# A change to a kernel

A Trainium2 kernel in raw Bass. Each change is traced through the code before it is run; then its result is given, and at the end why.

## The inputs

From the reference program:

~~~python
kernel_name = 'mk_xattn_ffn_d1_seqx_r4_1e1269'
~~~

The reference program's inputs, by name, type and shape:

~~~text
x: float32 [4, 512, 512]
ctx_512: float32 [4, 512, 128]
L0_xattn_W0: float32 [8, 128, 64]
L0_xattn_a_self0: float32 [8, 64]
L0_xattn_a_neigh0: float32 [8, 64]
L0_xattn_b0: float32 [8, 64]
L0_xattn_W1: float32 [8, 512, 64]
L0_xattn_a_self1: float32 [8, 64]
L0_xattn_a_neigh1: float32 [8, 64]
L0_xattn_b1: float32 [8, 64]
L0_ffn_gate_up_proj: float32 [4, 512, 1024]
L0_ffn_down_proj: float32 [4, 512, 512]
~~~

## The kernel

This version passes the check below. Parts that the changes do not touch are left out, as marked.

~~~python
from contextlib import ExitStack
import concourse.bass as bass
from concourse import mybir
F32 = mybir.dt.float32
F32R = mybir.dt.float32r
BF16 = mybir.dt.bfloat16
I32 = mybir.dt.int32
U32 = mybir.dt.uint32
ALU = mybir.AluOpType
ACT = mybir.ActivationFunctionType
AX = mybir.AxisListType
RMAX = bass.bass_isa.ReduceOp.max
RSUM = bass.bass_isa.ReduceOp.add
P = 128
RING = 9
HEXP = 4
YB = 3
WARM = 8
HI, LO = 0, 1
TERMS = ((HI, HI), (HI, LO), (LO, HI))
LN_EPS = 1e-5
MASK = 1e10
ROUNDINGS = 2.0 ** -20
UNDERFLOW = 110.0
GENERAL_SIGNALS = (
# ... lines 26 to 34 left out
    def __init__(self, nc, gen, sems, bank, dram, sizes):
        self.nc, self.t, self.s, self.bank, self.dram = nc, gen, sems, bank, dram
        self.B, self.N, self.D, self.F_IN, self.H, self.FO, self.E, self.KC, self.DI = sizes
        self.loads = (4, self.KC + 3)
    def layer_no(self, b, layer):
        return b * 2 + layer
    def head_no(self, b, layer, h):
        return b * (2 * self.H) + h + layer * self.H
    def unit(self, b, layer, h, e):
        return b * (2 * self.H * self.E) + h * self.E + (layer * self.H * self.E + e)
    def chunk_no(self, b, layer, c):
        return b * (1 + self.KC) + layer + c
# ... lines 47 to 160 left out
            def adj(e):
                return (t["x"][:, e, :].rearrange("p (g r) -> p g r", r=E),
                        t["mask"][:, e, :, :].rearrange("p r g -> p g r"), s["adj"])
# ... lines 164 to 226 left out
            def free():
                dve.wait_ge(s["turned"], 1 + g * KC + B * (1 + KC))
# ... lines 229 to 318 left out
def build(nc, x, ctx, W0, a_self0, a_neigh0, b0, W1, a_self1, a_neigh1, b1, gate_up, down, out,
          ctx_t, W0_t, W1_t, b0_t, b1_t, gate_up_t, down_t):
    B, N, D = x.shape
    F_IN = ctx.shape[2]
    H, _, FO = W0.shape
    E = gate_up.shape[0]
    KC = D // P
    DI = down.shape[1]
# ... lines 327 to 331 left out
    y_table = [nc.dram_tensor(f"y_table{b}", [N, D], F32).ap() for b in range(B)]
    f_table = [nc.dram_tensor(f"f_table{b}", [N, 1], U32).ap() for b in range(B)]
    y_rows = [table.rearrange("(g t) d -> t g d", t=E) for table in y_table]
    f_rows = [table.rearrange("(g e) o -> g (e o)", e=E) for table in f_table]
    with ExitStack() as stack:
        def sem(name):
            return stack.enter_context(nc.semaphore(name))
        def sb_in(where):
            return lambda name, shape, dt=F32: where.enter_context(nc.sbuf_tensor(name, shape, dt))
# ... lines 341 to 346 left out
        ctxT = sb("ctxT", [P, B, N])
        W0_f = sb("W0_f", [P, D])
        after_W0 = sb("after_W0", [P, 5 * D])
        xn = sb("xn", [P, B, D])
# ... lines 351 to 356 left out
        ones = sb("ones", [P, 1])
        b0_col = sb("b0_col", [P, KC])
        b0_neg = sb("b0_neg", [P, KC])
        minus_one = sb("minus_one", [P, 1])
        top8 = sb("top8", [P, B, E, 8])
        found = sb("found", [P, B, E, 8], U32)
        f_row = sb("f_row", [P, B, E], U32)
        ff_row = sb("ff_row", [P, B, E], U32)
        xmv = sb("xmv", [P, B * E, 2])
        x2stat = sb("x2stat", [P, E, B, 6])
        x2mv = sb("x2mv", [P, E, B, 2])
        rstd = sb("rstd", [P, E, B])
        xrstd = sb("xrstd", [P, B * E])
        veps = sb("veps", [P, E, B])
        xveps = sb("xveps", [P, B * E])
        minus_half = sb("minus_half", [P, B * E])
        rowmax = sb("rowmax", [P, 4])
        allmax = sb("allmax", [P, 4])
        rowsum = sb("rowsum", [P, 1 + KC])
        allsum = sb("allsum", [P, 1 + KC])
        colsum = sb("colsum", [P, 1])
        bound = sb("bound", [P, 6])
        gap = sb("gap", [P, B * E])
        lead = sb("lead", [P, B * E])
        sure = sb("sure", [P, B * E])
        sure_n = sb("sure_n", [P, 1])
        flag = sb("flag", [1, 1], I32)
        xstat = x2stat
        hT = acts
        xnT = acts
        W1p = wide
        inner_parts = wide
        sil = hexp
        a_abs = yexp[0:H, 1, 0:4 * FO].rearrange("p (j o) -> p j o", j=4)
        main.close()
        BEFORE_WIDE = B * E * D + 4 * KC * D
        BEFORE_CTX = BEFORE_WIDE + 2 * KC * D + 4 * RING * D
        raw = ExitStack()
        sb = sb_in(raw)
        sb("raw_before", [P, BEFORE_WIDE])
        wide_raw = sb("wide_raw", [P, KC, 2, D])
        ring_raw = sb("ring_raw", [P, RING, 2, 2 * D])
        raw.close()
        first = ExitStack()
        sb = sb_in(first)
        sb("first_before", [P, BEFORE_CTX])
        first_parts = sb("first_parts", [P, 2, KC, 2, P], F32R)
        first_sil = sb("first_sil", [P, 2, D])
        first_xnT = sb("first_xnT", [P, 2, KC, 2, P], F32R)
        first.close()
        gsb = sb_in(stack)
        gen = {
            "x": gsb("gen_x", [P, E, D]),
            "mask": gsb("gen_mask", [P, E, E, P]),
            "ctx": gsb("gen_ctx", [P, E, F_IN]),
            "W": gsb("gen_W", [P, KC, D]),
            "a": gsb("gen_a", [P, 2, D]),
            "bias": gsb("gen_bias", [P, D]),
            "inT": gsb("gen_inT", [P, KC, N]),
            "feat": gsb("gen_feat", [P, E, D]),
            "prod": gsb("gen_prod", [P, D]),
            "score": gsb("gen_score", [P, 2, E, H]),
            "diag": gsb("gen_diag", [P, E, P]),
            "z": gsb("gen_z", [P, N]),
            "leaky": gsb("gen_leaky", [P, N]),
            "logit": gsb("gen_logit", [P, N]),
            "prob": gsb("gen_prob", [P, N]),
            "probT": gsb("gen_probT", [P, E, P]),
            "row": gsb("gen_row", [P, 4]),
            "att": gsb("gen_att", [P, E, D]),
            "exp": gsb("gen_exp", [P, E, D]),
            "ident": gsb("gen_ident", [P, P]),
            "ones": gsb("gen_ones", [P, P]),
            "stat": gsb("gen_stat", [P, E, 6]),
            "mv": gsb("gen_mv", [P, E, 2]),
            "veps": gsb("gen_veps", [P, E]),
            "rstd": gsb("gen_rstd", [P, E]),
            "power": gsb("gen_power", [P, E]),
            "gate_up": gsb("gen_gate_up", [P, KC, D2]),
            "down": gsb("gen_down", [P, KC, D]),
            "xn": gsb("gen_xn", [P, B, D]),
            "silu": gsb("gen_silu", [P, D]),
            "inner": gsb("gen_inner", [P, KC, B * P]),
        }
        bank = [stack.enter_context(nc.psum_tensor(f"bank{i}", [P, 512], F32)) for i in range(8)]
        Z_BANK = (0, 1, 2, 3, 4, 5, 6, 1, 4, 7, 6, 0, 4, 6, 3, 7)
        Y_BANK = (7, 0, 2, 3, 5, 1, 2, 3, 7, 5, 0, 1, 2, 6, 5, 0)
        XN_BANK = (4, 3, 3, 3, 2, 5, 3, 4, 4, 5, 1, 2, 6, 4, 3, 0)
        GATE_BANK = (4, 7, 5, 6, 2, 5, 2, 3, 3, 2, 7, 4, 6, 3, 3, 7)
        UP_BANK = (1, 2, 0, 0, 6, 0, 6, 0, 0, 6, 2, 0, 5, 6, 0, 1)
        IN_BANK = (6, 1, 1, 3)
        DOWN_BANK = (4, 7, 1, 7, 4, 7, 5, 1, 7, 1, 4, 2, 5, 4, 6, 3)
        SURE_BANK = 0
        x_loaded = [sem(f"x_loaded{b}") for b in range(B)]
        ctx_loaded = [sem(f"ctx_loaded{b}") for b in range(B)]
        w_loaded = [sem(f"w_loaded{f}") for f in range(3)]
        b0_loaded = sem("b0_loaded")
        b0_made = sem("b0_made")
        b1_loaded = sem("b1_loaded")
        ring_loaded = [sem(f"ring_loaded{s}") for s in range(RING)]
        y_stored = [sem(f"y_stored{t}") for t in range(E)]
        f_stored = [sem(f"f_stored{b}") for b in range(B)]
        ff_loaded = [[sem(f"ff_loaded{b}_{v}") for v in range(2)] for b in range(B)]
        gathered = [[sem(f"gathered{b}_{v}") for v in range(2)] for b in range(B)]
        again_loaded = sem("again_loaded")
        out_stored = sem("out_stored")
        consts_made = sem("consts_made")
        warm_done = sem("warm_done")
        b1_made = sem("b1_made")
        w_hi = sem("w_hi")
        w_lo = sem("w_lo")
        r_hi = sem("r_hi")
        r_lo = sem("r_lo")
        r_lo_dve = sem("r_lo_dve")
        h_done = sem("h_done")
        h_exp = sem("h_exp")
        h_neg = sem("h_neg")
        h_rest = sem("h_rest")
        h_made = sem("h_made")
        h_hi = sem("h_hi")
        h_lo = sem("h_lo")
        h_lo_pool = sem("h_lo_pool")
        y_seeded = sem("y_seeded")
        y_done = sem("y_done")
        y_exp = sem("y_exp")
        y_made = sem("y_made")
        top_found = sem("top_found")
        row_found = sem("row_found")
        f_made = sem("f_made")
        xstat_made = sem("xstat_made")
        xmv_made = sem("xmv_made")
        x2stat_made = sem("x2stat_made")
        x2mv_made = sem("x2mv_made")
        rstd_made = sem("rstd_made")
        xn_made = sem("xn_made")
        xn_turned = sem("xn_turned")
        xnT_hi = sem("xnT_hi")
        xnT_lo = sem("xnT_lo")
        gate_done = sem("gate_done")
        up_done = sem("up_done")
        silu_made = sem("silu_made")
        in_made = sem("in_made")
        in_hi = sem("in_hi")
        first_in_lo = sem("first_in_lo")
        in_lo = sem("in_lo")
        in_lo_dve = sem("in_lo_dve")
        in_read = sem("in_read")
        in_turned = sem("in_turned")
        down_done = sem("down_done")
        out_made = sem("out_made")
        small_made = sem("small_made")
        all_made = sem("all_made")
        bound_step = sem("bound_step")
        sure_made = sem("sure_made")
        sure_counted = sem("sure_counted")
        flag_made = sem("flag_made")
        W1_v = W1.rearrange("h (c p) o -> p c h o", p=P)
        GU_v = gate_up.rearrange("e (k p) d -> e p k d", p=P)
        DN_v = down.rearrange("e (i p) d -> e p i d", p=P)
        FIRST_KINDS = (("G", 0), ("G", 1), ("G", 2), ("G", 3), ("D", 0), ("D", 1))
        KINDS = (("G", 0), ("G", 1), ("D", 0), ("G", 2), ("G", 3), ("D", 1))
        PER_E = len(KINDS)
        def kind_of(r):
            return (KINDS if r >= PER_E else FIRST_KINDS)[r % PER_E]
        def gu_ring(e, c):
            return PER_E * e + (KINDS if e else FIRST_KINDS).index(("G", c))
        def dn_ring(e, j):
            return PER_E * e + (KINDS if e else FIRST_KINDS).index(("D", j))
        R_LO_DVE = (1, 3, 5, 6, 7, 8, 11, 15, 19, 20, 23)
        H_LO_DVE = (0, 1, 2, 3, 9, 10, 14, 15)
        IN_LO_DVE = (4, 5, 6, 7, 8, 9, 10, 11)
        BELOW_DVE = (0, 2)
        def wait_r_lo(engine, r):
            if r in R_LO_DVE:
                engine.wait_ge(r_lo_dve, R_LO_DVE.index(r) + 1)
            else:
                engine.wait_ge(r_lo, r + 1 - sum(g < r for g in R_LO_DVE))
        def wait_h_lo(engine, n):
            if n in H_LO_DVE:
                engine.wait_ge(h_lo, H_LO_DVE.index(n) + 1)
            else:
                engine.wait_ge(h_lo_pool, n + 1 - sum(g < n for g in H_LO_DVE))
        def wait_in_lo(engine, n):
            if n in IN_LO_DVE:
                engine.wait_ge(in_lo_dve, IN_LO_DVE.index(n) + 1)
            else:
                engine.wait_ge(in_lo, n - KC + 1 - sum(g < n for g in IN_LO_DVE))
        gen_sems = {name: sem("gen_" + name) for name in GENERAL_SIGNALS}
        general = General(nc, gen, gen_sems, bank, dict(
            x=x_rows, ctx=ctx_rows, W0=W0, a_self0=a_self0, a_neigh0=a_neigh0, b0=b0, W1=W1_v, a_self1=a_self1,
            a_neigh1=a_neigh1, b1=b1, gate_up=GU_v, down=DN_v, out=out), (B, N, D, F_IN, H, FO, E, KC, DI))
        def unless_sure(engine, program):
            engine.wait_ge(flag_made, 1)
            n_sure = engine.value_load(flag[0:1, 0:1])
            with engine.If(n_sure < B * N):
                engine.wait_ge(out_stored, 16 * B * E)
                program(engine)
        def unless_sure_hinted(engine, program, mark):
            engine.wait_ge(flag_made, 1)
            n_sure = engine.value_load(flag[0:1, 0:1])
            name = f"general_{nc.next_id()}"
            engine.br_lt(n_sure, B * N, on_true=name + "_run", on_false=name + "_end").branch_hint(mark)
            with nc.body(name + "_run", valid_engines=[engine.engine]):
                engine.wait_ge(out_stored, 16 * B * E)
                program(engine)
                engine.br(name + "_end")
            nc.switch_bb(name + "_end")
        block = stack.enter_context(nc.Block(no_gpsimd_drain=True))
        @block.sync
        def _(sp):
            def load_ctx(b):
                sp.dma_start(ctxT[:, b, :], ctx_t[b]).then_inc(ctx_loaded[b], 16)
            def load_b1(_):
                sp.dma_start(b1_rows[:, :], b1_t).then_inc(b1_loaded, 16)
            def load_w(f):
                sp.dma_start(wide_raw[:, 2 * f - 2:2 * f, LO, :], W1_t[f - 1]).then_inc(w_loaded[f], 16)
            def load_x(b):
                sp.dma_start(x_sb[:, b, :, :], x_rows[b]).then_inc(x_loaded[b], 16)
            def load_r(r):
                if r >= RING:
                    e, (kind, c) = (r - RING) // PER_E, kind_of(r - RING)
                    if kind == "G":
                        sp.wait_ge(up_done, KC * e + (c + 1 if e else KC))
                    elif c == 0 and e:
                        sp.wait_ge(in_read, (KC - 1) * (e - 1) + 2)
                    else:
                        sp.wait_ge(down_done, B * (e + 1))
                kind, c = kind_of(r)
                src = gate_up_t[r // PER_E, c] if kind == "G" else down_t[r // PER_E, c]
                sp.dma_start(ring_raw[:, r % RING, LO, :], src).then_inc(ring_loaded[r % RING], 16)
            def store_y(n):
                sp.wait_ge(y_made, n + 1)
                sp.dma_start(y_rows[n // E][n % E], val[:, n % E, :]).then_inc(y_stored[n % E], 16)
            def store_f(b):
                sp.wait_ge(f_made, E * (b + 1))
                sp.dma_start(f_rows[b], f_row[:, b, :]).then_inc(f_stored[b], 16)
            def store_out(e, b):
                sp.wait_ge(out_made, B * e + b + 1)
                sp.dma_start(out_rows[b, e], x_sb[:, b, e, :]).then_inc(out_stored, 16)
            def again_ctx():
                for t in range(E):
                    sp.wait_ge(y_stored[t], 16 * B)
                sp.dma_start(val[:, :, :].rearrange("p b (t f) -> p b t f", t=E),
                             ctx_rows.rearrange("b g t f -> g b t f")).then_inc(again_loaded, 16)
            def again_w():
                sp.wait_ge(small_made, 1)
                sp.wait_ge(y_made, B * E)
                sp.dma_start(val[:, 0:2, :], W1_t[0]).then_inc(again_loaded, 16)
                sp.dma_start(val[:, 2:4, :], W1_t[1]).then_inc(again_loaded, 16)
                sp.dma_start(yexp[:, 0, :], W0_t).then_inc(again_loaded, 16)
                for j, a in enumerate((a_self0, a_neigh0, a_self1, a_neigh1)):
                    sp.dma_start(a_abs[:, j, :], a).then_inc(again_loaded, 16)
            def again_x(b):
                if b == 0:
                    sp.wait_ge(small_made, 6)
                else:
                    sp.wait_ge(xstat_made, E * b)
                sp.dma_start(val[:, :, :], x_rows[b]).then_inc(again_loaded, 16)
            load_ctx(0)
            load_w(1)
            load_b1(0)
            load_ctx(1)
            load_x(0)
            load_ctx(3)
            load_w(2)
            load_x(1)
            load_r(0)
            load_r(5)
            load_ctx(2)
            load_r(1)
            load_r(4)
            load_r(2)
            load_x(3)
            load_r(3)
            load_x(2)
            store_f(0)
            store_y(0)
            store_y(1)
            store_y(2)
            load_r(7)
            store_y(3)
            store_y(4)
            store_f(1)
            store_y(5)
            store_y(6)
            store_y(7)
            load_r(6)
            store_y(8)
            store_y(9)
            store_f(2)
            store_y(10)
            store_y(11)
            load_r(8)
            store_y(12)
            store_f(3)
            store_y(13)
            store_y(14)
            store_y(15)
            store_out(0, 0)
            again_ctx()
            load_r(9)
# ... lines 658 to 705 left out
            def r_low(r):
                pool.wait_ge(r_hi, r + 1)
                nc.gpsimd.tensor_tensor(ring[:, r % RING, LO, :], ring_raw[:, r % RING, LO, :],
                                        ring[:, r % RING, HI, :].bitcast(F32), ALU.subtract).then_inc(r_lo, 1)
            def h_low(b, c):
                n = KC * b + c
                pool.wait_ge(h_hi, n + 1)
                nc.gpsimd.tensor_tensor(hT[:, b % 2, c, LO, :], hexp[:, n % HEXP, :],
                                        hT[:, b % 2, c, HI, :].bitcast(F32), ALU.subtract).then_inc(h_lo_pool, 1)
            def follow(b, e):
                pool.wait_ge(f_stored[b], 16)
                if e >= 2:
                    pool.wait_ge(ff_loaded[b][e % 2], 16)
                nc.gpsimd.indirect_dma_start(
                    out=ff_row[:, b, e:e + 1], out_offset=None, in_=f_table[b][:, :],
                    in_offset=bass.IndirectOffsetOnAxis(ap=f_row[:, b, e:e + 1], axis=0))\
                    .then_inc(ff_loaded[b][e % 2], 16)
            def gather(b, e):
                for t in range(E):
                    pool.wait_ge(y_stored[t], 16 * (b + 1))
                pool.wait_ge(ff_loaded[b][e % 2], 16 * (e // 2 + 1))
                pool.wait_ge(row_found, E * b + e + 1)
                if e >= 2:
                    pool.wait_ge(x2stat_made, B * (e - 2) + b + 1)
                nc.gpsimd.indirect_dma_start(
                    out=x_sb[:, b, e, :], out_offset=None, in_=y_table[b][:, :],
                    in_offset=bass.IndirectOffsetOnAxis(ap=ff_row[:, b, e:e + 1], axis=0),
                    compute_op=ALU.add).then_inc(gathered[b][e % 2], 16)
            def x2_inverse(e, b):
                last = b + 1 if e == 0 else b + 2
                pool.wait_ge(x2mv_made, 2 * (B * e + last))
                nc.gpsimd.tensor_tensor(rstd[:, e, b:last], veps[:, e, b:last], minus_half[:, b:last], ALU.pow)\
                    .then_inc(rstd_made, 1)
            def inner_low(e, c):
                n = KC * e + c
                pool.wait_ge(in_hi, n + 1)
                nc.gpsimd.tensor_tensor(inner_parts[:, c, LO, :], sil[:, c, :],
                                        inner_parts[:, c, HI, :].bitcast(F32), ALU.subtract).then_inc(in_lo, 1)
            def x_inverse():
                pool.wait_ge(xmv_made, B * E + 1)
                nc.gpsimd.tensor_tensor(xrstd[:, :], xveps[:, :], minus_half[:, :], ALU.pow).then_inc(xmv_made, 1)
            def all_maxima():
                pool.wait_ge(small_made, 6)
                nc.gpsimd.partition_all_reduce(allmax[:, :], rowmax[:, :], P, RMAX).then_inc(all_made, 1)
                nc.gpsimd.partition_all_reduce(allsum[:, :], rowsum[:, :], P, RSUM).then_inc(all_made, 1)
# ... lines 751 to 765 left out
            gather(1, 0)
            h_low(3, 0)
            h_low(3, 1)
            gather(1, 1)
            gather(0, 1)
            follow(2, 0)
            x2_inverse(0, 1)
            follow(2, 1)
            follow(0, 3)
            gather(2, 0)
            gather(0, 2)
            follow(1, 2)
            r_low(4)
            x2_inverse(0, 2)
            follow(3, 0)
            follow(3, 1)
            follow(1, 3)
            gather(3, 0)
            gather(3, 1)
            gather(2, 1)
            x2_inverse(0, 3)
            gather(1, 2)
            follow(2, 2)
            x2_inverse(1, 0)
            follow(2, 3)
            follow(3, 2)
            x2_inverse(1, 2)
            gather(2, 2)
            gather(3, 2)
            x2_inverse(2, 0)
            gather(0, 3)
            gather(2, 3)
            r_low(9)
            x2_inverse(2, 2)
            gather(1, 3)
            follow(3, 3)
            r_low(10)
            gather(3, 3)
            x2_inverse(3, 0)
            r_low(12)
            r_low(13)
            r_low(14)
            r_low(16)
            r_low(17)
            x2_inverse(3, 2)
            r_low(18)
            all_maxima()
            r_low(21)
            r_low(22)
            inner_low(3, 0)
            inner_low(3, 1)
            x_inverse()
            inner_low(3, 2)
            inner_low(3, 3)
            unless_sure(pool, general.gpsimd)
        @block.scalar
        def _(act):
            def w_high(f):
                act.wait_ge(w_loaded[f], 16)
                nc.scalar.mul(W1p[:, 2 * f - 2:2 * f, HI, :], wide_raw[:, 2 * f - 2:2 * f, LO, :], -1.0)\
                    .then_inc(w_hi, 1)
            def r_high(r):
                act.wait_ge(ring_loaded[r % RING], 16 * (r // RING + 1))
                nc.scalar.copy(ring[:, r % RING, HI, :], ring_raw[:, r % RING, LO, :]).then_inc(r_hi, 1)
            def h_exp_of(b, c):
                n = KC * b + c
                act.wait_ge(h_done, n + 1)
                if n >= HEXP:
                    wait_h_lo(act, n - HEXP)
                nc.scalar.activation(hexp[:, n % HEXP, :], bank[Z_BANK[n]][:, :], ACT.Exp, bias=b0_col[:, c:c + 1])\
                    .then_inc(h_exp, 1)
            def h_below(b, c):
                n = KC * b + c
                act.wait_ge(h_exp, n + 1)
                nc.scalar.activation(hexp[:, n % HEXP, :], hexp[:, n % HEXP, :], ACT.Relu, bias=ones[:, 0:1],
                                     scale=-1.0).then_inc(h_rest, 1)
            def h_high(b, c):
                n = KC * b + c
                act.wait_ge(h_made, n + 1)
                if b >= 2:
                    act.wait_ge(y_done, E * (b - 1))
                if n in BELOW_DVE:
                    nc.scalar.mul(hT[:, b % 2, c, HI, :], hexp[:, n % HEXP, :], -1.0).then_inc(h_hi, 1)
                else:
                    nc.scalar.copy(hT[:, b % 2, c, HI, :], hexp[:, n % HEXP, :]).then_inc(h_hi, 1)
            def seed(n):
                if n == 0:
                    act.wait_ge(warm_done, WARM)
                    act.wait_ge(b1_loaded, 16)
                    nc.scalar.activation(b1_rows[:, :], b1_rows[:, :], ACT.Identity, bias=ones[:, 0:1])\
                        .then_inc(b1_made, 1)
                    act.wait_ge(b1_made, 1)
                nc.scalar.copy(bank[Y_BANK[n]][:, :], b1_rows[:, :]).then_inc(y_seeded, 1)
            def y_exp_of(n):
                act.wait_ge(y_done, n + 1)
                if n >= YB:
                    act.wait_ge(y_made, n - YB + 1)
                nc.scalar.activation(yexp[:, n % YB, :], bank[Y_BANK[n]][:, :], ACT.Exp, bias=minus_one[:, 0:1])\
                    .then_inc(y_exp, 1)
            def turned_xn(e, b):
                n = B * e + b
                act.wait_ge(xn_turned, n + 1)
                turned = bank[XN_BANK[n]][:, :].rearrange("p (k g) -> p k g", k=KC)
                if e == 0:
                    if b >= 2:
                        act.wait_ge(up_done, b - 1)
                    nc.scalar.copy(first_xnT[:, b % 2, :, HI, :], turned).then_inc(xnT_hi, 1)
                else:
                    if e == 1:
                        act.wait_ge(y_done, E * (B - 1))
                    if e == 2:
                        act.wait_ge(y_done, E * B)
                    if e == 3:
                        act.wait_ge(up_done, 2 * KC)
                    nc.scalar.copy(xnT[:, (e - 1) % 2, :, HI, b * P:(b + 1) * P], turned).then_inc(xnT_hi, 1)
            def first_silu(b):
                act.wait_ge(gate_done, b + 1)
                if b == 1:
                    act.wait_ge(h_done, KC * B)
                if b >= 2:
                    act.wait_ge(in_turned, b - 1)
                nc.scalar.activation(first_sil[:, 1 - b % 2, :], bank[GATE_BANK[b]][:, :], ACT.Silu)\
                    .then_inc(silu_made, 1)
            def first_inner_high(b):
                act.wait_ge(in_turned, b + 1)
                if b == 0:
                    act.wait_ge(h_done, KC * B)
                if b >= 2:
                    act.wait_ge(down_done, b - 1)
                nc.scalar.copy(first_parts[:, b % 2, :, HI, :],
                               bank[IN_BANK[b]][:, :].rearrange("p (c g) -> p c g", c=KC)).then_inc(in_hi, 1)
            def silu_of(e, c):
                n = KC * e + c
                act.wait_ge(gate_done, n + 1)
                if e > 1:
                    wait_in_lo(act, n - KC)
                elif c == 0:
                    act.wait_ge(h_lo, len(H_LO_DVE))
                    act.wait_ge(h_lo_pool, KC * B - len(H_LO_DVE))
                nc.scalar.activation(sil[:, c, :], bank[GATE_BANK[n]][:, :], ACT.Silu).then_inc(silu_made, 1)
            def inner_high(e, c):
                n = KC * e + c
                act.wait_ge(in_made, n + 1)
                if e == 1:
                    act.wait_ge(y_done, E * B)
                elif c < KC - 1:
                    act.wait_ge(in_read, (KC - 1) * (e - 2) + c + 1)
                else:
                    act.wait_ge(down_done, B * e)
                nc.scalar.copy(inner_parts[:, c, HI, :], sil[:, c, :]).then_inc(in_hi, 1)
            act.dma_start(W0_f[:, :], W0_t).then_inc(w_loaded[0], 16)
            act.dma_start(b0_col[:, :], b0_t).then_inc(b0_loaded, 16)
            act.wait_ge(consts_made, 5)
            nc.scalar.activation(colsum[:, :], ones[:, :], ACT.Exp)
            act.wait_ge(b0_loaded, 16)
            nc.scalar.mul(b0_neg[:, :], b0_col[:, :], -1.0).then_inc(b0_made, 1)
            w_high(1)
            h_exp_of(0, 0)
            h_exp_of(0, 1)
            h_exp_of(0, 2)
            h_below(0, 1)
            h_exp_of(0, 3)
            h_high(0, 0)
            seed(0)
            act.wait_ge(h_made, 1)
            seed(1)
            h_high(0, 1)
            h_below(0, 3)
            act.wait_ge(h_made, 3)
            seed(2)
            w_high(2)
            act.wait_ge(h_made, 4)
            seed(3)
            h_exp_of(1, 0)
            h_high(0, 2)
            h_below(1, 0)
            h_high(0, 3)
            h_exp_of(1, 1)
            h_exp_of(1, 2)
            r_high(0)
            h_below(1, 1)
            y_exp_of(0)
            h_exp_of(1, 3)
            h_below(1, 2)
            h_high(1, 0)
            h_below(1, 3)
            h_high(1, 1)
            act.wait_ge(h_made, 6)
            seed(4)
            y_exp_of(1)
            y_exp_of(2)
            h_high(1, 2)
            act.wait_ge(h_made, 8)
            seed(5)
            h_exp_of(2, 0)
            y_exp_of(3)
            act.wait_ge(y_made, 3)
            seed(6)
            r_high(1)
            h_high(1, 3)
            h_below(2, 0)
            act.wait_ge(y_made, 4)
            seed(7)
            h_exp_of(2, 1)
            r_high(2)
            h_below(2, 1)
            h_exp_of(2, 2)
            y_exp_of(4)
            h_high(2, 0)
            h_below(2, 2)
            h_high(2, 1)
            act.wait_ge(h_made, 10)
            seed(8)
            h_exp_of(2, 3)
            act.wait_ge(y_made, 5)
            seed(9)
            h_below(2, 3)
            h_high(2, 2)
            y_exp_of(5)
            h_high(2, 3)
            act.wait_ge(h_made, 12)
            seed(10)
            y_exp_of(6)
            h_exp_of(3, 0)
            y_exp_of(7)
            h_exp_of(3, 1)
            act.wait_ge(y_made, 6)
            seed(11)
            h_below(3, 0)
            h_below(3, 1)
            act.wait_ge(y_made, 7)
            seed(12)
            y_exp_of(8)
            y_exp_of(9)
            h_high(3, 0)
            h_high(3, 1)
            h_exp_of(3, 2)
            y_exp_of(10)
            act.wait_ge(h_made, 14)
            seed(13)
            r_high(3)
            act.wait_ge(y_made, 10)
            seed(14)
            h_below(3, 2)
            y_exp_of(11)
            turned_xn(0, 0)
            act.wait_ge(y_made, 11)
            seed(15)
            h_exp_of(3, 3)
            r_high(4)
            h_below(3, 3)
            h_high(3, 2)
            r_high(5)
            h_high(3, 3)
            turned_xn(0, 1)
            y_exp_of(12)
            y_exp_of(13)
            y_exp_of(14)
            y_exp_of(15)
            first_silu(0)
            r_high(6)
            turned_xn(0, 2)
            first_inner_high(0)
            first_silu(1)
            r_high(7)
            r_high(8)
            first_silu(2)
            first_inner_high(1)
            turned_xn(0, 3)
            turned_xn(1, 0)
            turned_xn(1, 1)
            turned_xn(1, 2)
            first_inner_high(2)
            turned_xn(1, 3)
            first_silu(3)
            first_inner_high(3)
            r_high(9)
            silu_of(1, 0)
            r_high(10)
            turned_xn(2, 0)
            inner_high(1, 0)
            silu_of(1, 1)
            r_high(11)
            silu_of(1, 2)
            r_high(12)
            inner_high(1, 1)
            turned_xn(2, 1)
            turned_xn(2, 2)
            inner_high(1, 2)
            turned_xn(2, 3)
            silu_of(1, 3)
            inner_high(1, 3)
            r_high(13)
            r_high(14)
            r_high(15)
            turned_xn(3, 0)
            r_high(16)
            silu_of(2, 0)
            r_high(17)
            silu_of(2, 1)
            turned_xn(3, 1)
# ... lines 1067 to 1091 left out
            def w_low(f):
                dve.wait_ge(w_hi, f)
                cols = slice(2 * f - 2, 2 * f)
                nc.vector.scalar_tensor_tensor(W1p[:, cols, LO, :], wide_raw[:, cols, LO, :], -1.0,
                                               W1p[:, cols, HI, :].bitcast(F32), ALU.mult, ALU.subtract)\
                    .then_inc(w_lo, 1)
            def r_low(r):
                dve.wait_ge(r_hi, r + 1)
                nc.vector.tensor_tensor(ring[:, r % RING, LO, :], ring_raw[:, r % RING, LO, :],
                                        ring[:, r % RING, HI, :].bitcast(F32), ALU.subtract).then_inc(r_lo_dve, 1)
            def h_below(b, c):
                n = KC * b + c
                dve.wait_ge(h_exp, n + 1)
                nc.vector.tensor_scalar(hexp[:, n % HEXP, :], hexp[:, n % HEXP, :], 1.0, -1.0, ALU.min, ALU.add)\
                    .then_inc(h_neg, 1)
# ... lines 1107 to 1120 left out
            def h_low(b, c):
                n = KC * b + c
                dve.wait_ge(h_hi, n + 1)
                if n in BELOW_DVE:
                    nc.vector.scalar_tensor_tensor(hT[:, b % 2, c, LO, :], hexp[:, n % HEXP, :], -1.0,
                                                   hT[:, b % 2, c, HI, :].bitcast(F32), ALU.mult, ALU.subtract)\
                        .then_inc(h_lo, 1)
                else:
                    nc.vector.tensor_tensor(hT[:, b % 2, c, LO, :], hexp[:, n % HEXP, :],
                                            hT[:, b % 2, c, HI, :].bitcast(F32), ALU.subtract).then_inc(h_lo, 1)
            def y_value(n):
                dve.wait_ge(y_exp, n + 1)
                if n >= E:
                    dve.wait_ge(y_stored[n % E], 16 * (n // E))
                nc.vector.scalar_tensor_tensor(val[:, n % E, :], yexp[:, n % YB, :], 1.0, bank[Y_BANK[n]][:, :],
                                               ALU.min, ALU.max).then_inc(y_made, 1)
            def find_top(b, e):
                if e == 0:
                    dve.wait_ge(x_loaded[b], 16)
                nc.vector.max(top8[:, b, e, :], x_sb[:, b, e, :]).then_inc(top_found, 1)
            def find_row(b, e):
                dve.wait_ge(top_found, E * b + e + 1)
                nc.vector.max_index(found[:, b, e, :], top8[:, b, e, :], x_sb[:, b, e, :]).then_inc(row_found, 1)
            def rows(b):
                dve.wait_ge(row_found, E * (b + 1))
                for e in range(E):
                    nc.vector.tensor_scalar(f_row[:, b, e:e + 1], found[:, b, e, 0:1], float(N - 1), None,
                                            ALU.min).then_inc(f_made, 1)
            def x2_stats(e, b):
                dve.wait_ge(gathered[b][e % 2], 16 * (e // 2 + 1))
                nc.vector.bn_stats(x2stat[:, e, b, :], x_sb[:, b, e, :]).then_inc(x2stat_made, 1)
            def x2_moments(e, b):
                dve.wait_ge(x2stat_made, B * e + b + 1)
                nc.vector.bn_aggr(x2mv[:, e, b, :], x2stat[:, e, b, :]).then_inc(x2mv_made, 1)
                dve.wait_ge(x2mv_made, 2 * (B * e + b) + 1)
                nc.vector.tensor_scalar(veps[:, e, b:b + 1], x2mv[:, e, b, 1:2], LN_EPS, None, ALU.add)\
                    .then_inc(x2mv_made, 1)
            def normalize(e, b):
                dve.wait_ge(rstd_made, b + 1 if e == 0 else B + 2 * (e - 1) + b // 2 + 1)
                if e > 0:
                    dve.wait_ge(xn_turned, B * (e - 1) + b + 1)
                nc.vector.tensor_scalar(xn[:, b, :], x_sb[:, b, e, :], x2mv[:, e, b, 0:1], rstd[:, e, b:b + 1],
                                        ALU.subtract, ALU.mult).then_inc(xn_made, 1)
            def turned_low(e, b):
                n = B * e + b
                dve.wait_ge(xnT_hi, n + 1)
                turned = bank[XN_BANK[n]][:, :].rearrange("p (k g) -> p k g", k=KC)
                parts = first_xnT[:, b % 2, :, :, :] if e == 0 else xnT[:, (e - 1) % 2, :, :, b * P:(b + 1) * P]
                nc.vector.tensor_tensor(parts[:, :, LO, :], turned, parts[:, :, HI, :].bitcast(F32), ALU.subtract)\
                    .then_inc(xnT_lo, 1)
            def first_inner(b):
                dve.wait_ge(silu_made, b + 1)
                dve.wait_ge(up_done, b + 1)
                nc.vector.tensor_tensor(first_sil[:, 1 - b % 2, :], bank[UP_BANK[b]][:, :], first_sil[:, 1 - b % 2, :],
                                        ALU.mult).then_inc(in_made, 1)
            def first_inner_low(b):
                dve.wait_ge(in_hi, b + 1)
                nc.vector.tensor_tensor(first_parts[:, b % 2, :, LO, :],
                                        bank[IN_BANK[b]][:, :].rearrange("p (c g) -> p c g", c=KC),
                                        first_parts[:, b % 2, :, HI, :].bitcast(F32), ALU.subtract)\
                    .then_inc(first_in_lo, 1)
            def inner(e, c):
                n = KC * e + c
                dve.wait_ge(silu_made, n + 1)
                dve.wait_ge(up_done, n + 1)
                nc.vector.tensor_tensor(sil[:, c, :], bank[UP_BANK[n]][:, :], sil[:, c, :], ALU.mult)\
                    .then_inc(in_made, 1)
            def inner_low(e, c):
                n = KC * e + c
                dve.wait_ge(in_hi, n + 1)
                nc.vector.tensor_tensor(inner_parts[:, c, LO, :], sil[:, c, :],
                                        inner_parts[:, c, HI, :].bitcast(F32), ALU.subtract).then_inc(in_lo_dve, 1)
            def output(e, b):
                n = B * e + b
                dve.wait_ge(down_done, n + 1)
                dve.wait_ge(xn_made, n + 1)
                nc.vector.scalar_tensor_tensor(x_sb[:, b, e, :], x_sb[:, b, e, :], 1.0, bank[DOWN_BANK[n]][:, :],
                                               ALU.subtract, ALU.add).then_inc(out_made, 1)
            def ctx_maximum():
                dve.wait_ge(again_loaded, 16)
                dve.wait_ge(consts_made, 8)
                nc.vector.tensor_reduce(rowmax[:, 0:1], val[:, :, :], AX.XY, ALU.max, apply_absolute_value=True)\
                    .then_inc(small_made, 1)
            def small_maxima():
                dve.wait_ge(again_loaded, 16 * 8)
                nc.vector.tensor_reduce(rowsum[:, 0:1], yexp[:, 0, :], AX.X, ALU.max, apply_absolute_value=True)\
                    .then_inc(small_made, 1)
                nc.vector.tensor_reduce(rowsum[:, 1:1 + KC], val[:, :, :], AX.X, ALU.max, apply_absolute_value=True)\
                    .then_inc(small_made, 1)
                for layer in range(2):
                    nc.vector.tensor_reduce(rowmax[0:H, 1 + layer:2 + layer], a_abs[:, 2 * layer:2 * layer + 2, :],
                                            AX.XY, ALU.add, apply_absolute_value=True).then_inc(small_made, 1)
                nc.vector.tensor_reduce(rowmax[:, 3:4], b0_col[:, :], AX.X, ALU.max,
                                        apply_absolute_value=True).then_inc(small_made, 1)
            def x_stats(b, e):
                dve.wait_ge(again_loaded, 16 * (9 + b))
                if b == 0 and e == 0:
                    dve.wait_ge(x2mv_made, 2 * B * E)
                nc.vector.bn_stats(xstat[:, b, e, :], val[:, e, :]).then_inc(xstat_made, 1)
            def x_moments():
                dve.wait_ge(xstat_made, B * E)
                for t in range(B * E):
                    nc.vector.bn_aggr(xmv[:, t, :], xstat[:, t // E, t % E, :]).then_inc(xmv_made, 1)
                dve.wait_ge(xmv_made, B * E)
                nc.vector.tensor_scalar(xveps[:, :], xmv[:, :, 1], LN_EPS, None, ALU.add).then_inc(xmv_made, 1)
            def check_rows():
                steps = [0]
                def step(ins):
                    steps[0] += 1
                    ins.then_inc(bound_step, 1)
                    dve.wait_ge(bound_step, steps[0])
# ... lines 1232 to 1251 left out
            def count_flag():
                dve.wait_ge(sure_counted, 1)
                nc.vector.tensor_copy(flag[:, :], bank[SURE_BANK][0:1, 0:1]).then_inc(flag_made, 1)
# ... lines 1255 to 1332 left out
            h_low(3, 2)
            find_row(3, 1)
            find_top(3, 2)
            h_low(3, 3)
            find_row(3, 2)
            turned_low(0, 1)
            find_top(3, 3)
            find_row(3, 3)
            y_value(12)
            y_value(13)
            rows(3)
            x2_stats(0, 2)
            y_value(14)
            x2_moments(0, 2)
            first_inner(0)
            y_value(15)
            normalize(0, 2)
            r_low(5)
            r_low(6)
            turned_low(0, 2)
            first_inner_low(0)
            first_inner(1)
            r_low(7)
            x2_stats(0, 3)
            x2_moments(0, 3)
            x2_stats(1, 0)
            x2_stats(1, 1)
            normalize(0, 3)
            first_inner_low(1)
            x2_moments(1, 0)
            x2_stats(1, 2)
            x2_moments(1, 1)
            x2_stats(1, 3)
            x2_moments(1, 2)
            turned_low(0, 3)
            normalize(1, 0)
            normalize(1, 1)
            output(0, 0)
            x2_moments(1, 3)
            x2_stats(2, 0)
            x2_moments(2, 0)
            first_inner(2)
            normalize(1, 2)
            normalize(1, 3)
            x2_stats(2, 1)
            turned_low(1, 0)
            turned_low(1, 1)
            turned_low(1, 2)
            turned_low(1, 3)
            first_inner_low(2)
            x2_moments(2, 1)
            first_inner(3)
            output(0, 1)
            x2_stats(2, 2)
            r_low(8)
            ctx_maximum()
            normalize(2, 0)
            x2_stats(2, 3)
            x2_moments(2, 2)
            inner(1, 0)
            normalize(2, 1)
            first_inner_low(3)
            x2_moments(2, 3)
            output(0, 2)
            x2_stats(3, 0)
            inner(1, 1)
            normalize(2, 2)
            small_maxima()
            x2_moments(3, 0)
            x2_stats(3, 1)
            normalize(2, 3)
            turned_low(2, 0)
            x2_moments(3, 1)
            output(0, 3)
            r_low(11)
            turned_low(2, 1)
            x2_stats(3, 2)
            turned_low(2, 2)
            inner_low(1, 0)
            x2_stats(3, 3)
            inner_low(1, 1)
            x2_moments(3, 2)
            inner(1, 2)
            x2_moments(3, 3)
            inner_low(1, 2)
            inner(1, 3)
            normalize(3, 0)
            inner_low(1, 3)
            turned_low(2, 3)
            normalize(3, 1)
            x_stats(0, 0)
            output(1, 0)
            x_stats(0, 1)
            turned_low(3, 0)
            r_low(15)
            x_stats(0, 2)
            inner(2, 0)
            output(1, 1)
            normalize(3, 2)
            normalize(3, 3)
            x_stats(0, 3)
            turned_low(3, 1)
            inner(2, 1)
            turned_low(3, 2)
            turned_low(3, 3)
            output(1, 2)
            x_stats(1, 0)
            x_stats(1, 1)
            r_low(19)
            inner_low(2, 0)
            output(1, 3)
            x_stats(1, 2)
            x_stats(1, 3)
            inner(2, 2)
            x_stats(2, 0)
            x_stats(2, 1)
            inner_low(2, 1)
            x_stats(2, 2)
            r_low(20)
            inner_low(2, 2)
            x_stats(2, 3)
            inner(2, 3)
            inner_low(2, 3)
            x_stats(3, 0)
            x_stats(3, 1)
            output(2, 0)
            output(2, 1)
            inner(3, 0)
            output(2, 2)
            x_stats(3, 2)
            x_stats(3, 3)
            x_moments()
            inner(3, 1)
            r_low(23)
            inner(3, 2)
            inner(3, 3)
            output(2, 3)
            check_rows()
            output(3, 0)
            output(3, 1)
            output(3, 2)
            output(3, 3)
            count_flag()
            unless_sure_hinted(dve, general.vector, mark)
        @block.tensor
        def _(pe):
            def layer0(b, c):
                n = KC * b + c
                if c == 0:
                    pe.wait_ge(ctx_loaded[b], 16)
                if n == 0:
                    pe.wait_ge(w_loaded[0], 16)
                nc.tensor.matmul(bank[Z_BANK[n]][:, :], W0_f[:, c * P:(c + 1) * P], ctxT[:, b, :],
                                 start=True, stop=True).then_inc(h_done, 1)
            def layer1_part(n, c):
                b, t = n // E, n % E
                if c == 0:
                    pe.wait_ge(y_seeded, n + 1)
                for j, (w, v) in enumerate(TERMS):
                    last = nc.tensor.matmul(bank[Y_BANK[n]][:, :], hT[:, b % 2, c, w, t * P:(t + 1) * P],
                                            W1p[:, c, v, :], start=False, stop=(c == KC - 1 and j == 2),
                                            skip_group_check=True)
                if c == KC - 1:
                    last.then_inc(y_done, 1)
            def layer1(n):
                for c in range(KC):
                    layer1_part(n, c)
            def turn_xn(e, b):
                n = B * e + b
                pe.wait_ge(xn_made, n + 1)
                for k in range(KC):
                    last = nc.tensor.transpose(bank[XN_BANK[n]][:, k * P:(k + 1) * P], xn[:, b, k * P:(k + 1) * P],
                                               ident[:, :])
                last.then_inc(xn_turned, 1)
            def first_half(b, half, done):
                pe.wait_ge(xnT_lo, b + 1)
                if b == 0:
                    for c in range(KC):
                        wait_r_lo(pe, c)
                for k in range(KC):
                    for j, (w, v) in enumerate(TERMS):
                        last = nc.tensor.matmul(bank[(UP_BANK if half else GATE_BANK)[b]][:, :],
                                                first_xnT[:, b % 2, k, w, :],
                                                ring[:, 0:KC, v, (half * KC + k) * P:(half * KC + k + 1) * P],
                                                start=(k == 0 and j == 0), stop=(k == KC - 1 and j == 2))
                last.then_inc(done, 1)
            def first_gate(b):
                first_half(b, 0, gate_done)
            def first_up(b):
                first_half(b, 1, up_done)
            def turn_inner(b):
                pe.wait_ge(in_made, b + 1)
                for c in range(KC):
                    last = nc.tensor.transpose(bank[IN_BANK[b]][:, c * P:(c + 1) * P],
                                               first_sil[:, 1 - b % 2, c * P:(c + 1) * P], ident[:, :])
                last.then_inc(in_turned, 1)
            def first_down(b):
                pe.wait_ge(first_in_lo, b + 1)
                for i in range(KC):
                    r = dn_ring(0, i // 2)
                    if b == 0 and i % 2 == 0:
                        wait_r_lo(pe, r)
                    for j, (w, v) in enumerate(TERMS):
                        last = nc.tensor.matmul(bank[DOWN_BANK[b]][:, :], first_parts[:, b % 2, i, w, :],
                                                ring[:, r % RING, v, (i % 2) * D:(i % 2 + 1) * D],
                                                start=(i == 0 and j == 0), stop=(i == KC - 1 and j == 2))
                last.then_inc(down_done, 1)
            def expert_half(e, c, half, done):
                r = gu_ring(e, c)
                if c == 0:
                    pe.wait_ge(xnT_lo, B * (e + 1))
                wait_r_lo(pe, r)
                for k in range(KC):
                    col = (half * KC + k) * P
                    for j, (w, v) in enumerate(TERMS):
                        last = nc.tensor.matmul(bank[(UP_BANK if half else GATE_BANK)[KC * e + c]][:, :],
                                                ring[:, r % RING, w, col:col + P], xnT[:, (e - 1) % 2, k, v, :],
                                                start=(k == 0 and j == 0), stop=(k == KC - 1 and j == 2))
                last.then_inc(done, 1)
            def gate(e, c):
                expert_half(e, c, 0, gate_done)
            def up(e, c):
                expert_half(e, c, 1, up_done)
            def project_down(e, i, b):
                r = dn_ring(e, i // 2)
                for j, (w, v) in enumerate(TERMS):
                    last = nc.tensor.matmul(bank[DOWN_BANK[B * e + b]][:, :], inner_parts[:, i, w, b * P:(b + 1) * P],
                                            ring[:, r % RING, v, (i % 2) * D:(i % 2 + 1) * D],
                                            start=(i == 0 and j == 0), stop=(i == KC - 1 and j == 2))
                return last
            def down_of(e, i):
                wait_r_lo(pe, dn_ring(e, i // 2))
                wait_in_lo(pe, KC * e + i)
                for b in range(B):
                    last = project_down(e, i, b)
                last.then_inc(in_read, 1)
            def last_down(e, b):
                wait_r_lo(pe, dn_ring(e, 1))
                wait_in_lo(pe, KC * e + KC - 1)
                project_down(e, KC - 1, b).then_inc(down_done, 1)
            def count_sure():
                pe.wait_ge(sure_made, 1)
                nc.tensor.matmul(bank[SURE_BANK][0:1, 0:1], sure_n[:, 0:1], ones[:, 0:1], start=True, stop=True)\
                    .then_inc(sure_counted, 1)
            mark = pe.mark_branch_hint_location()
            pe.wait_ge(consts_made, 3)
            warm = hexp[:, 0, :].bitcast(BF16)
            for k in range(WARM):
                nc.tensor.matmul(bank[k % 8][:, :], ones_bf[:, :], warm[:, 0:512], start=True, stop=True)\
                    .then_inc(warm_done, 1)
            pe.wait_ge(consts_made, 8)
            layer0(0, 0)
            layer0(0, 1)
            layer0(0, 2)
            layer0(0, 3)
            layer0(1, 0)
            layer0(1, 1)
            layer0(1, 2)
            pe.wait_ge(h_made, 2)
            layer0(1, 3)
            pe.wait_ge(w_lo, 1)
            wait_h_lo(pe, 0)
            layer1_part(0, 0)
            layer1_part(1, 0)
            wait_h_lo(pe, 1)
            layer1_part(1, 1)
            layer1_part(0, 1)
            layer1_part(2, 0)
            layer1_part(2, 1)
            layer1_part(3, 0)
            layer1_part(3, 1)
            pe.wait_ge(w_lo, 2)
            wait_h_lo(pe, 2)
            layer1_part(2, 2)
            layer1_part(0, 2)
            wait_h_lo(pe, 3)
            layer1_part(0, 3)
            layer1_part(1, 2)
            layer1_part(1, 3)
            pe.wait_ge(h_made, 5)
            layer0(2, 0)
            layer1_part(3, 2)
            layer1_part(2, 3)
            layer1_part(3, 3)
            pe.wait_ge(y_made, 1)
            layer0(2, 1)
            pe.wait_ge(h_made, 7)
            layer0(2, 2)
            wait_h_lo(pe, 4)
            layer1_part(4, 0)
            wait_h_lo(pe, 5)
            layer1_part(4, 1)
            pe.wait_ge(y_made, 2)
            layer0(2, 3)
            layer1_part(5, 0)
            layer1_part(5, 1)
            wait_h_lo(pe, 6)
            layer1_part(4, 2)
            layer1_part(6, 0)
            layer1_part(6, 1)
            layer1_part(5, 2)
            layer1_part(7, 0)
# ... lines 1635 to 1838 left out
_INS = ['x', 'ctx_512', 'L0_xattn_W0', 'L0_xattn_a_self0', 'L0_xattn_a_neigh0', 'L0_xattn_b0', 'L0_xattn_W1',
        'L0_xattn_a_self1', 'L0_xattn_a_neigh1', 'L0_xattn_b1', 'L0_ffn_gate_up_proj', 'L0_ffn_down_proj']
def _layouts(np, inputs):
# ... lines 1842 to 1844 left out
    B, N, F = ctx.shape
    E, D, _ = gate_up.shape
    C = D // P
    return dict(
        ctx_t=np.ascontiguousarray(ctx.reshape(B, P, N // P, F).transpose(0, 3, 2, 1).reshape(B, F, N)),
        W0_t=np.ascontiguousarray(W0.transpose(1, 0, 2).reshape(F, D)),
        W1_t=np.ascontiguousarray(W1.transpose(1, 0, 2).reshape(2, 2, P, D).transpose(0, 2, 1, 3)),
        b0_t=np.ascontiguousarray(b0.reshape(C, P).T),
# ... lines 1853 to 1856 left out
def kernel(**inputs):
# ... lines 1858 to 1863 left out
    for name in _INS:
        a = _np.ascontiguousarray(inputs[name])
        arrays[f"in_{name}"] = a
        args.append(nc.dram_tensor(f"in_{name}", a.shape, _mybir.dt.from_np(a.dtype), kind="ExternalInput").ap())
    shape = inputs['x'].shape
    args.append(nc.dram_tensor("out_0", shape, _mybir.dt.float32, kind="ExternalOutput").ap())
    host = _layouts(_np, inputs)
    for name, a in host.items():
        arrays[f"in_{name}"] = a
        args.append(nc.dram_tensor(f"in_{name}", a.shape, _mybir.dt.from_np(a.dtype), kind="ExternalInput").ap())
# ... lines 1874 to 1877 left out
~~~

## The check

Each version is built for the chip and then run in the instruction-level simulator with its race detector on. The run must end, and the outputs must be finite and agree with the reference within bounds. A version can fail by a data race, a semaphore race, a deadlock, NaN or inf, wrong values, a read of memory that it has not written, or a refusal by the build. The simulator fills memory that was never written with NaN and refuses most reads of bytes that still belong to an earlier tile.

## Change 1, to the kernel above

~~~diff
--- before.py
+++ after.py
@@ -913,7 +913,8 @@
                 else:
                     act.wait_ge(down_done, B * e)
                 nc.scalar.copy(inner_parts[:, c, HI, :], sil[:, c, :]).then_inc(in_hi, 1)
-            act.dma_start(W0_f[:, :], W0_t).then_inc(w_loaded[0], 16)
+            act.dma_start(W0_f[:, 0:P], W0_t[:, 0:P]).then_inc(w_loaded[0], 16)
+            act.dma_start(W0_f[:, P:D], W0_t[:, P:D]).then_inc(w_loaded[0], 16)
             act.dma_start(b0_col[:, :], b0_t).then_inc(b0_loaded, 16)
             act.wait_ge(consts_made, 5)
             nc.scalar.activation(colsum[:, :], ones[:, :], ACT.Exp)
@@ -1480,8 +1481,8 @@
                 n = KC * b + c
                 if c == 0:
                     pe.wait_ge(ctx_loaded[b], 16)
-                if n == 0:
-                    pe.wait_ge(w_loaded[0], 16)
+                if n < 2:
+                    pe.wait_ge(w_loaded[0], 16 * (n + 1))
                 nc.tensor.matmul(bank[Z_BANK[n]][:, :], W0_f[:, c * P:(c + 1) * P], ctxT[:, b, :],
                                  start=True, stop=True).then_inc(h_done, 1)
             def layer1_part(n, c):
~~~

### Trace

1. Hunk 1 replaces one DMA on the scalar queue, `W0_f[:, :]` from `W0_t` with +16 on `w_loaded[0]`, by two: columns 0:P and columns P:D, each adding 16 to `w_loaded[0]`. Hunk 2 changes the PE wait in `layer0`: `n == 0` waited for 16; now n = 0 waits for 16 and n = 1 waits for 32. Buffers touched: `W0_f` [P, D] F32; semaphore `w_loaded[0]`.

2. Shapes. `KC = D // P`, and `bank` is [P, 512] with `rearrange("p (k g) -> p k g", k=KC)`, so D = 512 and KC = 4. The first DMA moves [128, 128] fp32, 512 bytes per partition; the second moves [128, 384], 1536 bytes per partition. `W0_t` is a [F, D] DRAM array, and F = 128 because `W0_f` was filled from it whole. Both slices keep a contiguous last dimension and agree in shape. Together they cover all 512 columns without overlap. Both operands are legal for a DMA issued from the scalar queue.

3. Readers of `W0_f` in the printed code: `layer0` reads `W0_f[:, c * P:(c + 1) * P]`. For n = 0, c = 0, columns 0:128 are read, the bytes of the first DMA. For n = 1, columns 128:256 are read, the bytes of the second. n = 2 and n = 3 read 256:512, also the second. Every later b repeats these columns.

4. Does the wait for 16 at n = 0 prove that the first DMA landed? Both DMAs are issued back to back on the scalar queue, with no wait between them, and both raise the same semaphore. The Trainium skill's DMA page on why a DMA increments its semaphore by 16 states that each participating SDMA engine posts its own +1, and that two DMAs in flight sharing one semaphore let the wait for the earlier one pass on the later one's early increments. With 128 partitions on each side, k = 16, so each DMA gives sixteen separate +1s.

5. A count by hand: the first DMA has 15 engines done and one lagging, so the value is 15. One engine of the second DMA finishes its share and the value is 16. PE passes `wait_ge(w_loaded[0], 16)` while the lagging engine's eight partitions of columns 0:128 are not yet written. Could ring order rule this out? On one engine the strongly ordered increment follows its earlier writes, but engines finish independently; engine 3 may complete both shares while engine 9 has completed none. Nothing in the code orders engine 9's first share before engine 3's second.

6. Does another wait cover the first DMA before `layer0(0, 0)`? PE waits first for `consts_made` 3, then `consts_made` 8, then `ctx_loaded[0]` 16, then `w_loaded[0]` 16. `ctx_loaded[0]` is raised by the sync queue's load of `ctxT[:, 0, :]`, another transfer. `consts_made` increments come from sections left out; their makers have no printed link to `W0_f`. So the value 16 is the only guard, and different increments can meet it.

7. The wait for 32 at n = 1: total of increments is 16 + 16 = 32, so it is reached only when both have landed. `layer0(0, 1)` follows `layer0(0, 0)` on PE, and n = 2, 3, 4 onward come after it in PE order. Those reads are sound, and no deadlock follows, since both DMAs have no preceding wait. `w_loaded[f]` for f = 1, 2 belongs to `load_w` and stays at one DMA each.

8. Other shared semaphores bear on whether the pattern is accepted: `again_loaded` takes several DMAs, but its waits are 16, then `16 * 8`, then `16 * (9 + b)`. `again_w` waits for `small_made` 1, set by `ctx_maximum` after the wait for 16, before it issues its seven. Thus 16 is met by one DMA only, and 128 is the full sum. Similarly `again_x(0)` waits for `small_made` 6. `gathered[b][e % 2]` waits are kept apart by `x2stat_made`. The existing code therefore separates each intermediate count from later increments; the new code does not.

9. Neighbours on the scalar queue: the extra DMA is followed by the `b0_col` load on `b0_loaded`, with its own semaphore, unaffected. `W0_f` shares space with no new name, and no address changes.

10. Weighing: coverage, shapes and final counts are right. The defect is the intermediate wait of 16 with two unordered DMAs in flight on one semaphore. It is also a possible read of unlanded columns, but the ambiguity of the wait is the direct fault and is met at the first `layer0`. Timing may happen to land the first DMA earlier, yet a detector of ordering should object regardless. The forecast is a semaphore race on `w_loaded[0]`.

Verdict before the run: it fails with a semaphore race (chance of passing: 6 in 100).

### Result

The version failed with a semaphore race.

~~~text
SemaphoreRace: PE (I-2543) waits for semaphore $108 w_loaded0 >= 16, which can be met by Activation (I-690) (incremented it to 16) and also by Activation (I-691) (incremented it to 32): on hardware the wait may pass after either.
~~~

## Trying a fix

Steps 4 and 5 found this fault: PE's wait for `w_loaded0 >= 16` in `layer0(0, 0)` can be met by either DMA, Activation I-690 or I-691. The repair gives columns `P:D` a completion semaphore of their own, which keeps both transfers in flight together.

~~~diff
--- before.py
+++ after.py
@@ -450,5 +450,5 @@
         x_loaded = [sem(f"x_loaded{b}") for b in range(B)]
         ctx_loaded = [sem(f"ctx_loaded{b}") for b in range(B)]
-        w_loaded = [sem(f"w_loaded{f}") for f in range(3)]
+        w_loaded = [sem(f"w_loaded{f}") for f in range(4)]
         b0_loaded = sem("b0_loaded")
         b0_made = sem("b0_made")
@@ -915,5 +915,5 @@
                 nc.scalar.copy(inner_parts[:, c, HI, :], sil[:, c, :]).then_inc(in_hi, 1)
             act.dma_start(W0_f[:, 0:P], W0_t[:, 0:P]).then_inc(w_loaded[0], 16)
-            act.dma_start(W0_f[:, P:D], W0_t[:, P:D]).then_inc(w_loaded[0], 16)
+            act.dma_start(W0_f[:, P:D], W0_t[:, P:D]).then_inc(w_loaded[3], 16)
             act.dma_start(b0_col[:, :], b0_t).then_inc(b0_loaded, 16)
             act.wait_ge(consts_made, 5)
@@ -1483,5 +1483,5 @@
                     pe.wait_ge(ctx_loaded[b], 16)
                 if n < 2:
-                    pe.wait_ge(w_loaded[0], 16 * (n + 1))
+                    pe.wait_ge(w_loaded[3 * n], 16)
                 nc.tensor.matmul(bank[Z_BANK[n]][:, :], W0_f[:, c * P:(c + 1) * P], ctxT[:, b, :],
                                  start=True, stop=True).then_inc(h_done, 1)
~~~

`w_loaded[0]` and `w_loaded[3]` each receive one DMA, so each wait for 16 is the full count. `layer0(0, 0)` reads only columns 0:P; PE order puts every reader of P:D after the second wait. `load_w` and `w_high` use indices 1 and 2 only. The new risk is one more semaphore: the printed ones reach about $199 by the message's numbering, and the size of `GENERAL_SIGNALS` is left out. The room probably suffices. Chance of passing: 88 in 100.

The patched version passed the check.

The run confirms that the build accepts the extra semaphore and that the race is gone; the patched version was not run on a chip. The patch cures the fault and gives up none of the split: both loads still go out back to back, each wait being for one load's full count. The room for the semaphore was a guess at left-out lines.

## Why change 1 failed

The rule that decides the case is the Trainium skill's, on its DMA page: with two DMAs in flight on one semaphore, early increments of the later one can fill the count that a wait for the earlier one expects, so that count does not show that the earlier one has landed. In the original kernel one load was the only source of the 16, so the wait at n = 0 was for that load's full count.

By the same page the result on a chip can be wrong too: `layer0(0, 0)` could multiply by bytes that the load has not yet written. This was not run on a chip.

The trace in hindsight. The forecast before the first run was right. Step 5 decided it, after step 4 asked what the wait proves. Step 7 holds: 32 is the full sum, so n = 1 was sound, and the patched version replaces that sum by a full count on each semaphore. Step 6 rested partly on left-out makers of `consts_made`. Step 8 holds too: "its seven" counts `again_w` rightly, 2 + 1 + 4 loads, and with the ctx load gives 8, matching `16 * 8`.

To carry over. When one DMA is split into two on the same semaphore, check every wait below the full sum: with both in flight, an intermediate count does not say which load landed.
